# A change to a kernel

A Trainium2 kernel in raw Bass. Each change is traced through the code before it is run; then its result is given, and at the end why.

## The inputs

From the reference program:

~~~python
kernel_name = 'mk_cond_resid_d2_seqx_r2_8d4c5d'
~~~

The reference program's inputs, by name, type and shape:

~~~text
x: float32 [8, 1024, 512]
itok_BxS_0_999: int32 [8, 1024]
itok_BxS_0_4: int32 [8, 1024]
cond_512: float32 [8, 256]
cond_64: float32 [8, 64]
fside_Bx32_0: float32 [8, 32]
mask_BxS_ik0: int32 [8, 1024]
L0_cond_pw_g: float32 [500, 512]
L0_cond_pw_b: float32 [500, 512]
L0_cond_cp_g: float32 [5, 512]
L0_cond_cp_b: float32 [5, 512]
L0_cond_tm_g: float32 [5, 512]
L0_cond_tm_b: float32 [5, 512]
L0_cond_ms_g: float32 [3, 512]
L0_cond_ms_b: float32 [3, 512]
L0_cond_mem_W1: float32 [256, 512]
L0_cond_mem_b1: float32 [512]
L0_cond_mem_W2: float32 [512, 512]
L0_cond_mem_b2: float32 [512]
L0_cond_mem_g: float32 [512]
L0_cond_mem_be: float32 [512]
L0_cond_noi_W1: float32 [64, 512]
L0_cond_noi_b1: float32 [512]
L0_cond_noi_W2: float32 [512, 512]
L0_cond_noi_b2: float32 [512]
L0_cond_noi_g: float32 [512]
L0_cond_noi_be: float32 [512]
L0_cond_res_W1: float32 [32, 512]
L0_cond_res_b1: float32 [512]
L0_cond_res_W2: float32 [512, 512]
L0_cond_res_b2: float32 [512]
L0_cond_res_g: float32 [512]
L0_cond_res_be: float32 [512]
L0_cond_int_W1: float32 [3072, 512]
L0_cond_int_b1: float32 [512]
L0_cond_int_W2: float32 [512, 512]
L0_cond_int_b2: float32 [512]
L0_cond_int_g: float32 [512]
L0_cond_int_be: float32 [512]
L0_cond_aw: float32 [6]
L1_cond_weight: float32 [512, 512]
L1_cond_bias: float32 [512]
L1_cond_affine_w: float32 [512, 256]
L1_cond_affine_b: float32 [512]
~~~

## The kernel

This version passes the check below. Parts that the changes do not touch are left out, as marked.

~~~python
from contextlib import ExitStack
import concourse.bass as bass
from concourse import mybir
F32 = mybir.dt.float32
F32R = mybir.dt.float32r
I32 = mybir.dt.int32
U16 = mybir.dt.uint16
ALU = mybir.AluOpType
ACT = mybir.ActivationFunctionType
AX = mybir.AxisListType
P = 128
D = 512
C = D // P
BATCH, SEQ = 8, 1024
TOKENS = BATCH * SEQ
TILES = TOKENS // P
GROUP = 512
TPG = GROUP // P
GROUPS = TOKENS // GROUP
KINDS, SCALES = 5, 3
QUAD = 32
TROWS = 3 * QUAD
HALF = P // 2
EPS = 1e-5
DEMOD_EPS = 1e-8
CLAMP = 256.0
GAIN = 1.0 / 16.0
MAGIC = 1597463007.0
COL_G, COL_BE, COL_B2, COL_BIAS, COL_AFFB, COL_B1 = range(6)
GBUF, GCBUF = 3, 1
# ... lines 31 to 39 left out
def build(nc, x, x_turned, sel, idx_pw, idx_k, pw_table, cp_table, mlp_x, mem_w1, noi_res_w1, mlp_w2, mlp_rows, row_src,
          tab_src, int_w1, int_w2, cols_in, b2_row, aw, weight_t, affine_t, eye, sel_cmp, out):
    with ExitStack() as ctx:
        def sb(name, shape, dt=F32):
            return ctx.enter_context(nc.sbuf_tensor(name, shape, dt))
        def sem(name):
            return ctx.enter_context(nc.semaphore(name))
        wname = ("t", "s", "h", "x", "w2", "l1")
        rname = ("a", "b", "c")
        with ExitStack() as before:
            def early(name, shape):
                return before.enter_context(nc.sbuf_tensor(name, shape, F32))[:]
# ... lines 52 to 116 left out
        pre = ctx.enter_context(nc.psum_tensor("pre", [P, C, GROUP], F32))
        uy = ctx.enter_context(nc.psum_tensor("uy", [P, 2, GROUP], F32))
        turn = ctx.enter_context(nc.psum_tensor("turn", [P, 2, GROUP], F32))
# ... lines 120 to 150 left out
        v_done, rows_hi, rows_ready, b_used = sem("v_done"), sem("rows_hi"), sem("rows_ready"), sem("b_used")
        sq_added, sq_folded, sum_hi, sum_lo, var_read, root_ready = (
            sem(n) for n in ("sq_added", "sq_folded", "sum_hi", "sum_lo", "var_read", "root_ready"))
        t_raw, t_hi, t_lo, t_used = sem("t_raw"), sem("t_hi"), sem("t_lo"), sem("t_used")
        s_raw, s_hi, s_lo, s_used = sem("s_raw"), sem("s_hi"), sem("s_lo"), sem("s_used")
# ... lines 156 to 164 left out
        def after(eng, s, n):
            if n > 0:
                eng.wait_ge(s, n)
        def filled(eng, *use):
            eng.wait_ge(turn_filled, use_of[use] + 1)
            return turn[:, use_of[use] % 2, :]
        def u_use(i, o):
            return 8 * i + o - (C if i == GROUPS - 1 else 0)
        def y_use(i, o):
            return 8 * i + C + o + (C if i == GROUPS - 2 else 0)
        def y_place(i, o):
            return tmp["b"][:, o, :] if i == GROUPS - 2 else ug[:, o, :]
        def x1_ring(i):
            return "c" if i == GROUPS - 1 else "a"
# ... lines 179 to 188 left out
        def xt_tile(t):
            return x_stage[t] if t in x_stage else xt[:, t % 2, :]
        def xt_arrived(eng, t):
            if t in x_stage:
                eng.wait_ge(ld[f"x{t}"], 16)
            else:
                eng.wait_ge(xt_loaded[t % 2], 16 * (t // 2 + 1 - (t > 3)))
        def gb_slot(t):
            return t - (t > 3)
        def gb_tile(t):
            return gb_stage if t == 3 else gb[:, gb_slot(t) % GBUF]
        def gb_sem(t):
            return ld["gb3"] if t == 3 else gb_loaded[gb_slot(t) % GBUF]
        def gb_arrived(eng, t):
            eng.wait_ge(gb_sem(t), 16 if t == 3 else 16 * (gb_slot(t) // GBUF + 1))
        def gc_tile(t):
            return gc_stage[t] if t in gc_stage else gc[:, t % GCBUF, :]
        def gc_sem(t):
            return ld[f"gc{t}"] if t in gc_stage else gc_loaded[t % GCBUF]
        def gc_arrived(eng, t):
            eng.wait_ge(gc_sem(t), 16 if t < 3 else 16 * (t - 1))
        h_high = lo["c"][:].rearrange("p j (c t) -> p j c t", c=C)
        h_rest = hi["c"][:].rearrange("p j (c t) -> p j c t", c=C)
        def apart(t):
            return gb_tile(t)[:, 0, :].bitcast(U16)
        def turned(t):
            i, j = t // TPG, t % TPG
            place = whole["b"][:, j + 1, :] if j < 2 or (j == 2 and i > 1) else tmp["c"][:, j, :]
            return place.bitcast(U16)
        def turn_landed(eng, t):
            eng.wait_ge(halves_turned[t % TPG], 16 * (t // TPG))
        def xT_arrived(eng, i, c):
            eng.wait_ge(xT_loaded[i % 2][c], 16 * (i // 2 + 1))
# ... lines 222 to 225 left out
            def put(name, place, source):
                sp.dma_start(place, source).then_inc(ld[name], 16)
            def square(w):
                return w.rearrange("(c p) d -> p c d", p=P)
            def w1_part(k):
                return square(int_w1[k * D:(k + 1) * D, :])
            def put_part(n, k, part):
                some = C // len(w_loaded[n])
                sp.dma_start(raw_w[n][:, part * some:(part + 1) * some, :], w1_part(k)[:, part * some:(part + 1) * some, :]).then_inc(
                    w_loaded[n][part], 16)
            def load_xt(t):
                if t > 3:
                    sp.wait_ge(a1_done, t - 3 if t < 6 else t - 1)
                sp.dma_start(xt_tile(t), x[t * P:(t + 1) * P, :]).then_inc(xt_loaded[t % 2], 16)
            def load_xT(i, c):
                if i > 1:
                    sp.wait_ge(out_stored[c], 16 * (i - 1))
                sp.dma_start(xT[:, i % 2, c, :], x_turned[c * P:(c + 1) * P, i * GROUP:(i + 1) * GROUP]).then_inc(
                    xT_loaded[i % 2][c], 16)
            def load_sel(i):
                after(sp, rows_ready, i)
                sp.dma_start(sel_in[:], sel[:, i * GROUP:(i + 1) * GROUP]).then_inc(sel_loaded, 16)
            def store(i, c):
                sp.wait_ge(y_done, i * C + c + 1)
                sp.dma_start(out[c * P:(c + 1) * P, i * GROUP:(i + 1) * GROUP], xT[:, i % 2, c, :]).then_inc(out_stored[c], 16)
            def turn_tile(t):
                i, j = t // TPG, t % TPG
                sp.wait_ge(halves_apart, t - TPG + 1)
                if j < 2 or (j == 2 and i > 1):
                    sp.wait_ge(pre_ready, i * C)
                else:
                    sp.wait_ge(u_ready, i * C)
                sp.dma_start_transpose(turned(t).rearrange("p (g k) -> p g k", k=P), apart(t)).then_inc(halves_turned[j], 16)
            def turn_rows(i):
                sp.wait_ge(e_ready, (i + 1) * TPG)
                sp.wait_ge(x1_raw, (i - 1) * C)
                sp.dma_start_transpose(numbers_turned.rearrange("p (g k) -> p g k", k=P), numbers_apart).then_inc(rows_turned, 16)
# ... lines 263 to 340 left out
        def _(pool):
# ... lines 342 to 355 left out
            def gather_gc(t):
                if t > 2:
                    pool.wait_ge(q_done, 1 if t == 3 else t)
                pool.indirect_dma_start(gc_tile(t), None, cp_table,
                                        bass.IndirectOffsetOnAxis(k_ids[:, t:t + 1], 0)).then_inc(gc_sem(t), 16)
            def rstd_x(t):
                if t >= 4:
                    pool.wait_ge(a_done, t - 3)
                pool.wait_ge(x_var, t + 1)
                nc.gpsimd.tensor_tensor(stat[:, t % 4, 0:1], vex[:, t % 4, :], half[:], ALU.pow).then_inc(x_rstd, 1)
            def rstd_a(t):
                pool.wait_ge(a_var, t + 1)
                after(pool, gate_done, t - 1)
                nc.gpsimd.tensor_tensor(ra[:, t % 2, :], vea[:, t % 2, :], half[:], ALU.pow).then_inc(a_rstd, 1)
            def low_h_weights(c):
                pool.wait_ge(hi_done["h"], c + 1)
                nc.gpsimd.tensor_tensor(w_lo["h"][:, c, :], raw_w["h"][:, c, :], w_hi["h"][:, c, :].bitcast(F32),
                                        ALU.subtract).then_inc(lo_done["h"], 1)
# ... lines 374 to 408 left out
            for i in range(1, GROUPS):
                f = (i + 1) * TPG
                more = i + 1 < GROUPS
                gather_gb(f - 1)
                gather_gc(f - 1)
                rstd_a(f - 1)
                if more:
                    gather_gb(f)
                    gather_gb(f + 1)
# ... lines 418 to 431 left out
        def _(act):
            def put(name, place, source):
                act.dma_start(place, source).then_inc(ld[name], 16)
            def high(n, c, scale):
                act.wait_ge(w_loaded[n][c * len(w_loaded[n]) // C], 16)
                nc.scalar.activation(w_hi[n][:, c, :], raw_w[n][:, c, :], ACT.Copy, scale=scale).then_inc(hi_done[n], 1)
            def table_high(n):
                act.wait_ge(ld[f"tab_{n}"], 16)
                nc.scalar.activation(tab[n][:], tab_raw[n], ACT.Copy).then_inc(tab_hi[n], 1)
            def gate(t):
                act.wait_ge(q_done, t + 1)
                act.wait_ge(a_rstd, t + 1)
                nc.scalar.activation(gb_tile(t)[:, 1, :], gb_tile(t)[:, 0, :], ACT.Copy, scale=ra[:, t % 2, :]).then_inc(gate_done, 1)
            def split_t(i, c):
                act.wait_ge(t_raw, i * C + c + 1)
                nc.scalar.activation(hi["a"][:, c, :], tmp["a"][:, c, :], ACT.Copy).then_inc(t_hi, 1)
            def split_s(i, c):
                act.wait_ge(s_raw, i * C + c + 1)
                if i and 0 < c < 3 + (i > 1):
                    act.wait_ge(halves_joined, (i - 1) * TPG + c)
                nc.scalar.activation(hi["b"][:, c, :], tmp["b"][:, c, :], ACT.Copy).then_inc(s_hi, 1)
            def part_halves(t):
                act.wait_ge(gate_done, t + 1)
                nc.scalar.activation(apart(t).rearrange("p (s d) -> p s d", s=2), gb_tile(t)[:, 1, :].bitcast(U16).rearrange("p (d s) -> p s d", s=2),
                                     ACT.Copy).then_inc(halves_apart, 1)
            def join_halves(t):
                turn_landed(act, t)
                act.wait_ge(u_ready, t // TPG * C)
                nc.scalar.activation(whole["c"][:, t % TPG, :].bitcast(U16).rearrange("p (d s) -> p s d", s=2),
                                     turned(t).rearrange("p (s d) -> p s d", s=2), ACT.Copy).then_inc(halves_joined, 1)
            def split_h(i, j):
                if i == 0:
                    src = filled(act, "h", i, j)
                else:
                    act.wait_ge(halves_joined, (i - 1) * TPG + j + 1)
                    src = whole["c"][:, j, :]
                nc.scalar.activation(lo["c"][:, j, :], src, ACT.Copy).then_inc(h_hi, 1)
            def split_x(i, c):
                xT_arrived(act, i, c)
                act.wait_ge(s_used, i * C + c + 1)
                nc.scalar.activation(hi["b"][:, c, :], xT[:, i % 2, c, :], ACT.Copy).then_inc(x_hi, 1)
            def join_rows(i):
                act.wait_ge(rows_turned, 16 * (i - 1))
                src = numbers_turned[0:TROWS].rearrange("p (j s k) -> p j s k", j=TPG, s=2)
                nc.scalar.activation(numbers_apart[0:TROWS].rearrange("p (j k s) -> p j s k", j=TPG, s=2), src, ACT.Copy).then_inc(rows_joined, 1)
            def split_rows(i):
                act.wait_ge(v_done, i + 1)
                after(act, b_used, i)
                nc.scalar.activation(rows[0:TROWS, :], sel_in[:].bitcast(F32), ACT.Copy).then_inc(rows_hi, 1)
            def hidden(i, o):
                act.wait_ge(pre_ready, i * C + o + 1)
                act.wait_ge(h_used, (i + 1) * C)
                nc.scalar.activation(tmp["c"][:, o, :], pre[:, o, :], ACT.Silu, bias=biasc[:, o, i // 2:i // 2 + 1]).then_inc(hid_raw, 1)
                act.wait_ge(hid_raw, i * C + o + 1)
                nc.scalar.activation(hi["c"][:, o, :], tmp["c"][:, o, :], ACT.Copy).then_inc(hid_hi, 1)
            def u_out(i, o):
                act.wait_ge(u_ready, i * C + o + 1)
                if o < 3:
                    after(act, root_ready, i)
                else:
                    act.wait_ge(sq_added, 3 * i + 1)
                nc.scalar.activation(sq[o], uy[:, u_use(i, o) % 2, :], ACT.Square, bias=b2c[:, 0, o:o + 1]).then_inc(sq_done, 1)
                after(act, y_done, min(i - 1, GROUPS - 3) * C + o + 1)
                nc.scalar.activation(ug[:, o, :], uy[:, o % 2, :], ACT.Identity, bias=b2c[:, 1, o:o + 1],
                                     scale=cols[:, COL_G, o:o + 1]).then_inc(uy_read, 1)
            def split_sum(i):
                act.wait_ge(sq_folded, i + 1)
                nc.scalar.activation(sum_r[0:HALF, 0, :], sq0[0:HALF, :], ACT.Copy).then_inc(sum_hi, 1)
            def read_var(i):
                bank = filled(act, "var", i)
                nc.scalar.activation(sq[2], bank, ACT.Copy).then_inc(var_read, 1)
            def add_be(i, c):
                act.wait_ge(x_lo, i * C + c + 1)
                nc.scalar.activation(xT[:, i % 2, c, :], xT[:, i % 2, c, :], ACT.Identity, bias=cols[:, COL_BE, c:c + 1]).then_inc(xbe_done, 1)
            def split_x1(i, c):
                act.wait_ge(x1_raw, i * C + c + 1)
                if i + 1 < GROUPS:
                    act.wait_ge(t_used, (i + 1) * C + c + 1)
                else:
                    act.wait_ge(u_ready, GROUPS * C)
                nc.scalar.activation(hi[x1_ring(i)][:, c, :], xT[:, i % 2, c, :], ACT.Copy, scale=style[:, c, i // 2:i // 2 + 1]).then_inc(x1_hi, 1)
            def y_out(i, o):
                act.wait_ge(y_ready, i * C + o + 1)
                act.wait_ge(x1_raw, i * C + o + 1)
                if i == GROUPS - 2:
                    act.wait_ge(pre_ready, GROUPS * C)
                bank = pre[:, o, :] if i == GROUPS - 1 else uy[:, o % 2, :]
                nc.scalar.activation(y_place(i, o), bank, ACT.Identity, bias=cols[:, COL_BIAS, o:o + 1],
                                     scale=dcoef[:, o, i // 2:i // 2 + 1]).then_inc(uy_read, 1)
# ... lines 521 to 554 left out
            nc.scalar.activation(mh[TROWS:P, :], uy[TROWS:P, 0, :], ACT.Copy).then_inc(mlp_act, 1)
            split_s(0, 2)
            split_h(0, 0)
            high("s", 3, wsm[:, 5:6])
            act.wait_ge(mlp1_add, 1)
            nc.scalar.activation(mh[0:TROWS, :], mh[0:TROWS, :], ACT.Silu).then_inc(mlp_act, 1)
            gate(1)
            split_s(0, 3)
            split_h(0, 1)
            gate(2)
            act.wait_ge(w_loaded["h"][0], 16)
            nc.scalar.activation(raw_w["h"], raw_w["h"], ACT.Copy, scale=wsm[:, 0:1]).then_inc(h_scaled, 1)
            act.wait_ge(h_scaled, 1)
            split_h(0, 2)
            for c in range(C):
                high("h", c, 1.0)
            gate(3)
            act.wait_ge(ld["row"], 16)
            nc.scalar.activation(row_hi, row_raw.rearrange("p (n c r) -> p n c r", n=3, c=C), ACT.Copy).then_inc(row_hi_done, 1)
            split_h(0, 3)
            split_x(0, 0)
            split_x(0, 1)
            split_x(0, 2)
            split_x(0, 3)
            act.wait_ge(mlp2_mm, 1)
            act.wait_ge(ld["w_r"], 16)
            nc.scalar.activation(wsum, wr_in, ACT.Copy, scale=wsm[:, 4:5]).then_inc(wr_scaled, 1)
            act.wait_ge(wx_sum, 1)
            nc.scalar.activation(w_hi["x"][:], wsum, ACT.Copy).then_inc(hi_done["x"], 1)
            act.wait_ge(batch_mm, 1)
            nc.scalar.activation(mh[0:TROWS, :], uy[0:TROWS, 0, :], ACT.Copy).then_inc(batch_copied, 1)
            act.wait_ge(w2_mean, 1)
            act.wait_ge(lo_done["x"], 1)
            for c in range(C):
                nc.scalar.activation(w_hi["w2"][:, c, :], raw_w["w2"][:, c, :], ACT.Identity, bias=ssum[:, c:c + 1]).then_inc(hi_done["w2"], 1)
            act.wait_ge(table_mm, 1)
            nc.scalar.activation(brow_lo, uy[QUAD:2 * QUAD, 1, :], ACT.Copy).then_inc(low_copied, 1)
            gate(4)
            act.wait_ge(bias_ready, 1)
            hidden(0, 0)
            act.wait_ge(ld["w_l1"], 16)
            nc.scalar.activation(squares, raw_w["l1"], ACT.Square).then_inc(l1_sq, 1)
            hidden(0, 1)
            hidden(0, 2)
            filled(act, "batch")
            nc.scalar.activation(mh, filled(act, "dsum"), ACT.Copy).then_inc(dsum_copied, 1)
            for c in range(2):
                nc.scalar.activation(w_hi["l1"][:, c, :], raw_w["l1"][:, c, :], ACT.Copy).then_inc(hi_done["l1"], 1)
            hidden(0, 3)
            for c in range(2, C):
                nc.scalar.activation(w_hi["l1"][:, c, :], raw_w["l1"][:, c, :], ACT.Copy).then_inc(hi_done["l1"], 1)
            split_rows(1)
            gate(5)
            part_halves(4)
            act.wait_ge(b2_ready, 1)
            filled(act, "dcoef")
            u_out(0, 0)
            split_t(1, 0)
            u_out(0, 1)
            part_halves(5)
            add_be(0, 0)
            split_t(1, 1)
            add_be(0, 1)
            u_out(0, 2)
            for i in range(1, GROUPS):
                n, more = i + 1, i + 1 < GROUPS
                t = i * TPG
                u_out(i - 1, 3)
                split_t(i, 2)
                join_halves(t)
                split_t(i, 3)
                split_sum(i - 1)
                split_s(i, 0)
                if i == 1:
                    gate(t + 2)
                    part_halves(t + 2)
                split_h(i, 0)
                join_halves(t + 1)
                split_s(i, 1)
                read_var(i - 1)
                split_h(i, 1)
                if i == 1:
                    add_be(0, 2)
                else:
                    join_halves(t + 2)
                split_s(i, 2)
                gate(t + 3)
                part_halves(t + 3)
                if i == 1:
                    add_be(0, 3)
                    split_s(i, 3)
                    join_halves(t + 2)
                    split_h(i, 2)
                else:
                    split_h(i, 2)
                    split_s(i, 3)
                join_halves(t + 3)
                split_h(i, 3)
                for c in range(C):
                    split_x1(i - 1, c)
                for c in range(C):
                    split_x(i, c)
                if more:
                    y_out(i - 1, 0)
                add_be(i, 0)
                if more:
                    y_out(i - 1, 1)
                    gate(n * TPG)
                    y_out(i - 1, 2)
                    part_halves(n * TPG)
                    y_out(i - 1, 3)
                hidden(i, 0)
                if more:
                    gate(n * TPG + 1)
                    part_halves(n * TPG + 1)
                hidden(i, 1)
                add_be(i, 1)
                hidden(i, 2)
                if more:
                    join_rows(n)
                add_be(i, 2)
                hidden(i, 3)
                if more:
                    split_rows(n)
                u_out(i, 0)
                add_be(i, 3)
                if more:
                    gate(n * TPG + 2)
                u_out(i, 1)
                if more:
                    split_t(n, 0)
                    part_halves(n * TPG + 2)
                u_out(i, 2)
                if more:
                    split_t(n, 1)
            i = GROUPS - 1
            u_out(i, 3)
            y_out(i - 1, 0)
            y_out(i - 1, 1)
            split_x1(i, 0)
            split_x1(i, 1)
            y_out(i - 1, 2)
            split_x1(i, 2)
            y_out(i - 1, 3)
            split_x1(i, 3)
            for o in range(C):
                y_out(i, o)
        @block.vector
        def _(dve):
            steps = [0]
            def link(ins):
                steps[0] += 1
                ins.then_inc(step, 1)
                dve.wait_ge(step, steps[0])
            def low(n, c, scale):
                dve.wait_ge(hi_done[n], c + 1)
                nc.vector.scalar_tensor_tensor(out=w_lo[n][:, c, :], in0=raw_w[n][:, c, :], scalar=scale, in1=w_hi[n][:, c, :].bitcast(F32),
                                               op0=ALU.mult, op1=ALU.subtract).then_inc(lo_done[n], 1)
            def low_table(n):
                dve.wait_ge(tab_hi[n], 1)
                q = slice(QUAD, 2 * QUAD)
                nc.vector.tensor_tensor(tab[n][q, :], tab_raw[n][q, :], tab[n][q, :].bitcast(F32), ALU.subtract).then_inc(tab_ready[n], 1)
            def x_moment(t):
                xt_arrived(dve, t)
                link(nc.vector.bn_stats(raw6[:, 0, :], xt_tile(t)))
                link(nc.vector.bn_aggr(mvx[:, t % 4, :], raw6[:, 0, :]))
                nc.vector.tensor_scalar(vex[:, t % 4, :], mvx[:, t % 4, 1:2], EPS, None, ALU.add).then_inc(x_var, 1)
            def expand_stat(t):
                dve.wait_ge(x_rstd, t + 1)
                link(nc.vector.scalar_tensor_tensor(out=stat[:, t % 4, 1:2], in0=mvx[:, t % 4, 0:1], scalar=-1.0, in1=stat[:, t % 4, 0:1],
                                                    op0=ALU.mult, op1=ALU.mult))
                if TPG <= t < 3 * TPG:
                    dve.wait_ge(turn_filled, use_of["rows", t // TPG - 1] + 1)
                if t < 2 * TPG:
                    src = stat[:, t % 4, :].unsqueeze(1).unsqueeze(3).to_broadcast([P, 3, 4, 8])
                    nc.vector.tensor_copy(expand[:, t % 4], src).then_inc(e_ready, 1)
                else:
                    src = stat[:, t % 4, :].bitcast(U16).rearrange("p (q s) -> p s q", s=2)
                    src = src.unsqueeze(2).unsqueeze(4).to_broadcast([P, 2, 4, 4, 8])
                    place = numbers_apart[:, t % 4 * 2 * P:(t % 4 + 1) * 2 * P]
                    nc.vector.tensor_copy(place.rearrange("p (s n q k) -> p s n q k", s=2, n=4, q=4), src).then_inc(e_ready, 1)
            def first_norm(t):
                dve.wait_ge(x_rstd, t + 1)
                gb_arrived(dve, t)
                g, b = gb_tile(t)[:, 0, :], gb_tile(t)[:, 1, :]
                nc.vector.scalar_tensor_tensor(out=g, in0=xt_tile(t), scalar=mvx[:, t % 4, 0:1], in1=g,
                                               op0=ALU.subtract, op1=ALU.mult).then_inc(a1_done, 1)
                dve.wait_ge(a1_done, t + 1)
                nc.vector.scalar_tensor_tensor(out=g, in0=g, scalar=stat[:, t % 4, 0:1], in1=b,
                                               op0=ALU.mult, op1=ALU.add).then_inc(a_done, 1)
                dve.wait_ge(a_done, t + 1)
                link(nc.vector.bn_stats(raw6[:, 1, :], g))
                link(nc.vector.bn_aggr(mva[:, t % 2, :], raw6[:, 1, :]))
                after(dve, a_rstd, t - 1)
                nc.vector.tensor_scalar(vea[:, t % 2, :], mva[:, t % 2, 1:2], EPS, None, ALU.add).then_inc(a_var, 1)
            def second_norm(t):
                gc_arrived(dve, t)
                g = gb_tile(t)[:, 0, :]
                nc.vector.scalar_tensor_tensor(out=g, in0=g, scalar=mva[:, t % 2, 0:1], in1=gc_tile(t),
                                               op0=ALU.subtract, op1=ALU.mult).then_inc(q_done, 1)
            def pick_rows(i):
                if i < 2:
                    numbers = filled(dve, "rows", i)[0:TROWS, :]
                else:
                    dve.wait_ge(rows_joined, i - 1)
                    numbers = sq12[0:TROWS, 1, :]
                dve.wait_ge(sel_loaded, 16 * (i + 1))
                nc.vector.scalar_tensor_tensor(out=sel_in[:].bitcast(F32), in0=sel_in[:], scalar=cmp[:, 0:1], in1=numbers,
                                               op0=ALU.is_equal, op1=ALU.mult).then_inc(v_done, 1)
            def low_rows(i):
                dve.wait_ge(rows_hi, i + 1)
                q = slice(2 * QUAD, TROWS)
                nc.vector.tensor_tensor(rows[q, :], sel_in[q, :].bitcast(F32), rows[q, :].bitcast(F32), ALU.subtract).then_inc(rows_ready, 1)
            def make_t(i, c):
                bank = filled(dve, "gt", i, c)
                xT_arrived(dve, i, c)
                if i == 0:
                    dve.wait_ge(vmat_ready, 1)
                elif i == 1:
                    dve.wait_ge(t_used, C)
                else:
                    dve.wait_ge(y_ready, (i - 1) * C)
                nc.vector.tensor_tensor(tmp["a"][:, c, :], bank, xT[:, i % 2, c, :], ALU.mult).then_inc(t_raw, 1)
            def low_t(i, c):
                dve.wait_ge(t_hi, i * C + c + 1)
                nc.vector.tensor_tensor(lo["a"][:, c, :], tmp["a"][:, c, :], hi["a"][:, c, :].bitcast(F32), ALU.subtract).then_inc(t_lo, 1)
            def make_s(i, c):
                bank = filled(dve, "gs", i, c)
                xT_arrived(dve, i, c)
                after(dve, pre_ready, i * C)
                nc.vector.tensor_tensor(tmp["b"][:, c, :], bank, xT[:, i % 2, c, :], ALU.mult).then_inc(s_raw, 1)
            def low_s(i, c):
                dve.wait_ge(s_hi, i * C + c + 1)
                nc.vector.tensor_tensor(lo["b"][:, c, :], tmp["b"][:, c, :], hi["b"][:, c, :].bitcast(F32), ALU.subtract).then_inc(s_lo, 1)
            def low_h(i, j):
                src = filled(dve, "h", i, j) if i == 0 else whole["c"][:, j, :]
                dve.wait_ge(h_hi, i * TPG + j + 1)
                nc.vector.tensor_tensor(hi["c"][:, j, :], src, lo["c"][:, j, :].bitcast(F32), ALU.subtract).then_inc(h_lo, 1)
            def low_x(i, c):
                dve.wait_ge(x_hi, i * C + c + 1)
                nc.vector.tensor_tensor(lo["b"][:, c, :], xT[:, i % 2, c, :], hi["b"][:, c, :].bitcast(F32), ALU.subtract).then_inc(x_lo, 1)
            def low_hid(i, o):
                dve.wait_ge(hid_hi, i * C + o + 1)
                nc.vector.tensor_tensor(lo["c"][:, o, :], tmp["c"][:, o, :], hi["c"][:, o, :].bitcast(F32), ALU.subtract).then_inc(hid_lo, 1)
            def add_square(i, k):
                dve.wait_ge(sq_done, i * C + k + 1)
                after(dve, sq_added, 3 * i + k - 1)
                if k < 3:
                    nc.vector.tensor_tensor(sq0[:], sq0[:], sq[k], ALU.add).then_inc(sq_added, 1)
                else:
                    nc.vector.scalar_tensor_tensor(out=sq0[:], in0=sq[k], scalar=C * EPS, in1=sq0[:],
                                                   op0=ALU.add, op1=ALU.add).then_inc(sq_added, 1)
            def fold_sum(i):
                dve.wait_ge(sq_added, 3 * i + 3)
                nc.vector.tensor_tensor(sq0[0:HALF, :], sq0[0:HALF, :], sq0[HALF:P, :], ALU.add).then_inc(sq_folded, 1)
            def low_sum(i):
                dve.wait_ge(sum_hi, i + 1)
                nc.vector.tensor_tensor(sum_r[HALF:P, 0, :], sq0[0:HALF, :], sum_r[0:HALF, 0, :].bitcast(F32), ALU.subtract).then_inc(sum_lo, 1)
            def begin_root(v, y, h):
                link(nc.vector.tensor_scalar(y.bitcast(I32), v.bitcast(I32), -0.5, MAGIC, ALU.mult, ALU.add))
                link(nc.vector.tensor_tensor(h, y, y, ALU.mult))
                link(nc.vector.tensor_tensor(h, v, h, ALU.mult))
                link(nc.vector.scalar_tensor_tensor(out=h, in0=h, scalar=-10.0 / 3.0, in1=h, op0=ALU.add, op1=ALU.mult))
            def end_root(v, y, h):
                link(nc.vector.scalar_tensor_tensor(out=y, in0=h, scalar=5.0, in1=y, op0=ALU.add, op1=ALU.mult))
                link(nc.vector.tensor_tensor(h, y, y, ALU.mult))
                link(nc.vector.scalar_tensor_tensor(out=h, in0=h, scalar=-27.0 / 1024.0, in1=v, op0=ALU.mult, op1=ALU.mult))
                return nc.vector.scalar_tensor_tensor(out=y, in0=h, scalar=9.0 / 16.0, in1=y, op0=ALU.add, op1=ALU.mult)
            def find_root(i, between):
                dve.wait_ge(var_read, i + 1)
                begin_root(sq[2], root[:], sq0[:])
                between()
                end_root(sq[2], root[:], sq0[:]).then_inc(root_ready, 1)
            def make_x1(i, c):
                dve.wait_ge(uy_read, u_use(i, c) + 1)
                if i + 1 < GROUPS:
                    dve.wait_ge(root_ready, i + 1)
                    rstd = root[:]
                else:
                    rstd = filled(dve, "root", i)
                link(nc.vector.tensor_tensor(ug[:, c, :], ug[:, c, :], rstd, ALU.mult))
                dve.wait_ge(xbe_done, i * C + c + 1)
                nc.vector.tensor_tensor(xT[:, i % 2, c, :], ug[:, c, :], xT[:, i % 2, c, :], ALU.add).then_inc(x1_raw, 1)
            def low_x1(i, c):
                dve.wait_ge(x1_hi, i * C + c + 1)
                nc.vector.scalar_tensor_tensor(out=lo[x1_ring(i)][:, c, :], in0=xT[:, i % 2, c, :], scalar=style[:, c, i // 2:i // 2 + 1],
                                               in1=hi[x1_ring(i)][:, c, :].bitcast(F32), op0=ALU.mult, op1=ALU.subtract).then_inc(x1_lo, 1)
            def all_x1(i):
                make_x1(i, 0)
                make_x1(i, 1)
                low_x1(i, 0)
                make_x1(i, 2)
                low_x1(i, 1)
                make_x1(i, 3)
                low_x1(i, 2)
                low_x1(i, 3)
            def finish(i, o):
                dve.wait_ge(uy_read, y_use(i, o) + 1)
                place = y_place(i, o)
                link(nc.vector.tensor_scalar(place, place, CLAMP, -CLAMP, ALU.min, ALU.max))
                nc.vector.tensor_tensor(xT[:, i % 2, o, :], place, xT[:, i % 2, o, :], ALU.add).then_inc(y_done, 1)
            nc.vector.memset(tmp["a"][:, 0, 0:2], 1.0 / D).then_inc(vmat_set, 1)
            link(nc.vector.memset(stat[:, :, 2:3], 1.0))
            link(nc.vector.memset(stat[:, :, 3:4], 0.0))
            x_moment(0)
            x_moment(1)
            expand_stat(0)
            x_moment(2)
            expand_stat(1)
            dve.wait_ge(ld["aw"], 16)
            link(nc.vector.tensor_reduce(soft[:, 2, 1:2], soft[:, 0, :], AX.X, ALU.max))
            nc.vector.tensor_scalar(soft[:, 2, 0:1], soft[:, 2, 1:2], -1.0, None, ALU.mult).then_inc(aw_max, 1)
            x_moment(3)
            expand_stat(2)
            dve.wait_ge(aw_exp, 1)
            link(nc.vector.tensor_reduce(soft[:, 2, 2:3], soft[:, 1, :], AX.X, ALU.add))
            nc.vector.reciprocal(soft[:, 2, 3:4], soft[:, 2, 2:3]).then_inc(aw_ready, 1)
            expand_stat(3)
            dve.wait_ge(aw_ready, 1)
            nc.vector.tensor_scalar(wsm, soft[:, 1, :], soft[:, 2, 3:4], None, ALU.mult).then_inc(aw_ready, 1)
            dve.wait_ge(ld["cmp"], 16)
            pick_rows(0)
            low_table("t")
            low_rows(0)
            dve.wait_ge(aw_ready, 2)
            make_t(0, 0)
            make_t(0, 1)
            low("t", 0, wsm[:, 1:2])
            low_t(0, 0)
            make_t(0, 2)
            low("t", 1, wsm[:, 1:2])
            low_t(0, 1)
            low_table("s")
            make_t(0, 3)
            low("t", 2, wsm[:, 1:2])
            low_t(0, 2)
            low("t", 3, wsm[:, 1:2])
            low_t(0, 3)
            make_s(0, 0)
            first_norm(0)
            make_s(0, 1)
            low("s", 0, wsm[:, 5:6])
            low_s(0, 0)
            second_norm(0)
            make_s(0, 2)
            low("s", 1, wsm[:, 5:6])
            low_s(0, 1)
            first_norm(1)
            dve.wait_ge(mlp1_mm, 1)
            dve.wait_ge(ld["mrows"], 16)
            nc.vector.tensor_tensor(mh[0:TROWS, :], uy[0:TROWS, 0, :], mrows[:, 0, :], ALU.add).then_inc(mlp1_add, 1)
            second_norm(1)
            low_h(0, 0)
            low("s", 2, wsm[:, 5:6])
            low_s(0, 2)
            first_norm(2)
            make_s(0, 3)
            low("s", 3, wsm[:, 5:6])
            low_s(0, 3)
            second_norm(2)
            bank = filled(dve, "mlp_h").rearrange("p (c r) -> p c r", c=C)
            nc.vector.tensor_copy(mhT, bank[:, :, 0:TROWS]).then_inc(mlp_hT, 1)
            dve.wait_ge(ld["cols"], 16)
            nc.vector.scalar_tensor_tensor(out=style[:], in0=bank[:, :, TROWS:TROWS + BATCH], scalar=GAIN,
                                           in1=cols[:, COL_AFFB, :].unsqueeze(2).to_broadcast([P, C, BATCH]),
                                           op0=ALU.mult, op1=ALU.add).then_inc(style_ready, 1)
            low_h(0, 1)
            first_norm(3)
            second_norm(3)
            low_h(0, 2)
            low_h(0, 3)
            dve.wait_ge(style_ready, 1)
            style4 = style[:].unsqueeze(2).to_broadcast([P, C, 4, BATCH])
            nc.vector.tensor_tensor(sstyle.rearrange("p c (r b) -> p c r b", b=BATCH), style4, style4, ALU.mult).then_inc(style_ready, 1)
            dve.wait_ge(mlp2_mm, 1)
            link(nc.vector.tensor_tensor(mh[0:TROWS, :], uy[0:TROWS, 0, :], mrows[:, 1, :], ALU.add))
            link(nc.vector.bn_stats(raw6[0:TROWS, 2, :], mh[0:TROWS, :]))
            link(nc.vector.bn_aggr(crow[0:TROWS, 0:2], raw6[0:TROWS, 2, :]))
            nc.vector.tensor_scalar(crow[0:TROWS, 2:3], crow[0:TROWS, 1:2], EPS, None, ALU.add).then_inc(c_var, 1)
            for c in range(C):
                low_x(0, c)
            dve.wait_ge(c_rs, 1)
            link(nc.vector.tensor_scalar(mh[0:TROWS, :], mh[0:TROWS, :], crow[0:TROWS, 0:1], crow[0:TROWS, 3:4], ALU.subtract, ALU.mult))
            link(nc.vector.tensor_tensor(mh[0:TROWS, :], mh[0:TROWS, :], mrows[:, 2, :], ALU.mult))
            nc.vector.tensor_tensor(mh[0:TROWS, :], mh[0:TROWS, :], mrows[:, 3, :], ALU.add).then_inc(c_ready, 1)
            dve.wait_ge(wr_scaled, 1)
            dve.wait_ge(ld["w_m"], 16)
            link(nc.vector.scalar_tensor_tensor(out=wsum.rearrange(flat), in0=wm_in.rearrange(flat), scalar=wsm[:, 2:3],
                                                in1=wsum.rearrange(flat), op0=ALU.mult, op1=ALU.add))
            bank = filled(dve, "mlp_c")
            for m in range(3):
                quad = slice(QUAD * m, QUAD * (m + 1))
                src = bank[:, 0:C * TROWS].rearrange("p (c r) -> p c r", c=C)[:, :, quad]
                nc.vector.tensor_scalar(mhT[:, :, quad], src, wsm[:, 2 + m:3 + m], None, ALU.mult).then_inc(cT_ready, 1)
            x_moment(4)
            dve.wait_ge(ld["w_n"], 16)
            nc.vector.scalar_tensor_tensor(out=wsum.rearrange(flat), in0=wn_in.rearrange(flat), scalar=wsm[:, 3:4],
                                           in1=wsum.rearrange(flat), op0=ALU.mult, op1=ALU.add).then_inc(wx_sum, 1)
            dve.wait_ge(ld["w_w2"], 16)
            link(nc.vector.tensor_reduce(ssum[:], raw_w["w2"], AX.X, ALU.add))
            nc.vector.tensor_scalar(ssum[:], ssum[:], -1.0 / D, None, ALU.mult).then_inc(w2_mean, 1)
            x_moment(5)
            expand_stat(4)
            expand_stat(5)
            dve.wait_ge(batch_mm, 1)
            dve.wait_ge(hi_done["x"], 1)
            nc.vector.tensor_tensor(w_lo["x"][:].rearrange(flat), wsum.rearrange(flat), w_hi["x"][:].bitcast(F32).rearrange(flat),
                                    ALU.subtract).then_inc(lo_done["x"], 1)
            first_norm(4)
            second_norm(4)
            dve.wait_ge(table_mm, 1)
            dve.wait_ge(low_copied, 1)
            link(nc.vector.tensor_tensor(brow, uy[0:QUAD, 1, :], brow_lo, ALU.add))
            link(nc.vector.tensor_copy(tab["b"][0:QUAD, :], brow))
            link(nc.vector.tensor_copy(tab["b"][2 * QUAD:TROWS, :], brow))
            nc.vector.tensor_tensor(tab["b"][QUAD:2 * QUAD, :], brow, tab["b"][0:QUAD, :].bitcast(F32), ALU.subtract).then_inc(tab_ready["b"], 1)
            bank = filled(dve, "batch")
            nc.vector.tensor_tensor(biasc[:], bank[:, 0:C * QUAD].rearrange("p (c r) -> p c r", c=C)[:, :, 0:BATCH],
                                    cols[:, COL_B1, :].unsqueeze(2).to_broadcast([P, C, BATCH]), ALU.add).then_inc(bias_ready, 1)
            first_norm(5)
            second_norm(5)
            x_moment(6)
            x_moment(7)
            expand_stat(6)
            for c in range(C):
                dve.wait_ge(hi_done["w2"], c + 1)
                nc.vector.scalar_tensor_tensor(out=w_lo["w2"][:, c, :], in0=raw_w["w2"][:, c, :], scalar=ssum[:, c:c + 1],
                                               in1=w_hi["w2"][:, c, :].bitcast(F32), op0=ALU.add, op1=ALU.subtract).then_inc(lo_done["w2"], 1)
            expand_stat(7)
            dve.wait_ge(ld["b2"], 16)
            link(nc.vector.bn_stats(raw6[:, 2, :], b2_in))
            link(nc.vector.bn_aggr(bmv[:], raw6[:, 2, :]))
            link(nc.vector.tensor_scalar(b2c[:, 0, :], cols[:, COL_B2, :], bmv[:, 0:1], None, ALU.subtract))
            nc.vector.tensor_tensor(b2c[:, 1, :], b2c[:, 0, :], cols[:, COL_G, :], ALU.mult).then_inc(b2_ready, 1)
            low_hid(0, 0)
            low_hid(0, 1)
            low_hid(0, 2)
            pick_rows(1)
            low_hid(0, 3)
            low_rows(1)
            bank = filled(dve, "dcoef")
            nc.vector.tensor_scalar(small[:, 1], bank[:, 0:C * QUAD].rearrange("p (c r) -> p c r", c=C)[:, :, 0:BATCH], DEMOD_EPS, None,
                                    ALU.add).then_inc(dco_in, 1)
            make_t(1, 0)
            low("l1", 0, 1.0)
            low_t(1, 0)
            low("l1", 1, 1.0)
            add_square(0, 1)
            make_t(1, 1)
            low("l1", 2, 1.0)
            low_t(1, 1)
            first_norm(6)
            second_norm(6)
            add_square(0, 2)
            make_t(1, 2)
            low("l1", 3, 1.0)
            for i in range(1, GROUPS):
                n, more = i + 1, i + 1 < GROUPS
                f = n * TPG
                low_t(i, 2)
                add_square(i - 1, 3)
                fold_sum(i - 1)
                make_t(i, 3)
                make_s(i, 0)
                low_sum(i - 1)
                low_t(i, 3)
                low_s(i, 0)
                make_s(i, 1)
                first_norm(f - 1)
                low_s(i, 1)
                low_h(i, 0)
                make_s(i, 2)
                second_norm(f - 1)
                low_h(i, 1)
                make_s(i, 3)
                if i > 1:
                    low_h(i, 2)
                low_s(i, 2)
                low_s(i, 3)
                if i == 1:
                    dve.wait_ge(dco_in, 1)
                    begin_root(small[:, 1], dcoef[:], small[:, 0])
                    link(end_root(small[:, 1], dcoef[:], small[:, 0]))
                    low_h(i, 2)
                if more:
                    x_moment(f)
                find_root(i - 1, lambda: low_h(i, 3))
                all_x1(i - 1)
                for c in range(C):
                    low_x(i, c)
                if more:
                    x_moment(f + 1)
                    expand_stat(f)
                    expand_stat(f + 1)
                    first_norm(f)
                    finish(i - 1, 0)
                    second_norm(f)
                    first_norm(f + 1)
                    x_moment(f + 2)
                    finish(i - 1, 1)
                    second_norm(f + 1)
                    x_moment(f + 3)
                    expand_stat(f + 2)
                    expand_stat(f + 3)
                    finish(i - 1, 2)
                    finish(i - 1, 3)
                low_hid(i, 0)
                low_hid(i, 1)
                if more:
                    pick_rows(n)
                low_hid(i, 2)
                low_hid(i, 3)
                if more:
                    low_rows(n)
                    first_norm(f + 2)
                    make_t(n, 0)
                    second_norm(f + 2)
                    low_t(n, 0)
                add_square(i, 1)
                if more:
                    make_t(n, 1)
                    low_t(n, 1)
                add_square(i, 2)
                if more:
                    make_t(n, 2)
            i = GROUPS - 1
            add_square(i, 3)
            bank = filled(dve, "var", i)
            nc.vector.tensor_copy(last_var, bank[:, 0:TPG]).then_inc(var_read, 1)
            finish(i - 1, 0)
            dve.wait_ge(last_rstd, 1)
            nc.vector.scalar_tensor_tensor(out=last_diag, in0=ident.unsqueeze(1).to_broadcast([P, TPG, P]), scalar=float(D),
                                           in1=last_root.unsqueeze(2).to_broadcast([P, TPG, P]), op0=ALU.mult,
                                           op1=ALU.mult).then_inc(last_scaled, 1)
            all_x1(i)
            for o in range(1, C):
                finish(i - 1, o)
            for o in range(C):
                finish(i, o)
        @block.tensor
        def _(pe):
            place = [0]
            def fill(*use):
                k = place[0]
                assert uses[k] == use, (uses[k], use)
                place[0] += 1
                if k >= 2:
                    pe.wait_ge(*last_read(uses[k - 2]))
                return turn[:, k % 2, :]
            def transposes(bank, src, rows_in, width):
                for c in range(C):
                    last = pe.transpose(bank[:, c * width:c * width + rows_in], src[:, c * P:(c + 1) * P], ident[0:rows_in, 0:rows_in])
                last.then_inc(turn_filled, 1)
            def rows_in(i):
                bank = fill("rows", i)
                for j in range(TPG):
                    pe.wait_ge(e_ready, i * TPG + j + 1)
                    src = expand[:, j].rearrange("p q s k -> p (q s k)")
                    last = pe.transpose(bank[0:TROWS, j * P:(j + 1) * P], src, ident)
                last.then_inc(turn_filled, 1)
            def gain(which, i, c):
                bank = fill("g" + which, i, c)
                pe.wait_ge(rows_ready, i + 1)
                if i == 0:
                    pe.wait_ge(tab_ready[which], 1)
                pe.matmul(bank, tab[which][:, c * P:(c + 1) * P], rows[:], start=True, stop=True).then_inc(turn_filled, 1)
            def turn_h(i, j):
                bank = fill("h", i, j)
                t = i * TPG + j
                pe.wait_ge(gate_done, t + 1)
                transposes(bank, gb_tile(t)[:, 1, :], P, P)
            def variance(i):
                bank = fill("var", i)
                pe.wait_ge(sum_lo, i + 1)
                pe.matmul(bank, vmat[:, 0:1].to_broadcast([P, P]), sum_r[:, 0, :], start=True, stop=True).then_inc(turn_filled, 1)
            def by_chunk(n, i, c, high, rest, hi_sem, hi_n, lo_sem, lo_n, used, first=False):
                if i == 0:
                    pe.wait_ge(hi_done[n], c + 1)
                pe.wait_ge(hi_sem, hi_n)
                for o in range(C):
                    if first:
                        after(pe, hid_raw, (i - 1) * C + o + 1)
                    pe.matmul(pre[:, o, :], w_hi[n][:, c, o * P:(o + 1) * P], high, start=first, stop=False)
                if i == 0:
                    pe.wait_ge(lo_done[n], c + 1)
                for o in range(C):
                    pe.matmul(pre[:, o, :], w_lo[n][:, c, o * P:(o + 1) * P], high, start=False, stop=False)
                pe.wait_ge(lo_sem, lo_n)
                for o in range(C):
                    last = pe.matmul(pre[:, o, :], w_hi[n][:, c, o * P:(o + 1) * P], rest, start=False, stop=False)
                last.then_inc(used, 1)
            def unit_t(i, c):
                by_chunk("t", i, c, hi["a"][:, c, :], lo["a"][:, c, :], t_hi, i * C + c + 1, t_lo, i * C + c + 1, t_used, first=c == 0)
            def unit_s(i, c):
                by_chunk("s", i, c, hi["b"][:, c, :], lo["b"][:, c, :], s_hi, i * C + c + 1, s_lo, i * C + c + 1, s_used)
            def unit_h(i, c):
                by_chunk("h", i, c, h_high[:, :, c, :], h_rest[:, :, c, :], h_hi, (i + 1) * TPG, h_lo, (i + 1) * TPG, h_used)
            def offsets(i):
                for o in range(C):
                    last = pe.matmul(pre[:, o, :], tab["b"][:, o * P:(o + 1) * P], rows[:], start=False, stop=False)
                last.then_inc(b_used, 1)
            def first_offsets():
                pe.wait_ge(tab_ready["b"], 1)
                for o in range(C):
                    last = pe.matmul(pre[:, o, :], tab["b"][:, o * P:(o + 1) * P], rows[:], start=False, stop=o < 2)
                    if o < 2:
                        last.then_inc(pre_ready, 1)
                last.then_inc(b_used, 1)
            def unit_x(i, o):
                if i == 0 and o == 0:
                    pe.wait_ge(lo_done["x"], 1)
                cut = slice(o * P, (o + 1) * P)
                for c in range(C):
                    pe.wait_ge(x_lo, i * C + c + 1)
                    pe.matmul(pre[:, o, :], w_hi["x"][:, c, cut], hi["b"][:, c, :], start=False, stop=False)
                    pe.matmul(pre[:, o, :], w_lo["x"][:, c, cut], hi["b"][:, c, :], start=False, stop=False)
                    last = pe.matmul(pre[:, o, :], w_hi["x"][:, c, cut], lo["b"][:, c, :], start=False, stop=c == C - 1 and (i > 0 or o > 1))
                if i or o > 1:
                    last.then_inc(pre_ready, 1)
            def uy_bank(k):
                if k < 2:
                    pe.wait_ge(*((batch_copied, 1), (tab_ready["b"], 1))[k])
                else:
                    pe.wait_ge(uy_read, k - 1)
                return uy[:, k % 2, :]
            def unit_u(i, o):
                if i == 0 and o == 0:
                    pe.wait_ge(lo_done["w2"], C)
                cut = slice(o * P, (o + 1) * P)
                bank = uy_bank(u_use(i, o))
                for c in range(C):
                    pe.wait_ge(hid_hi, i * C + c + 1)
                    pe.matmul(bank, w_hi["w2"][:, c, cut], hi["c"][:, c, :], start=c == 0, stop=False)
                    pe.matmul(bank, w_lo["w2"][:, c, cut], hi["c"][:, c, :], start=False, stop=False)
                    pe.wait_ge(hid_lo, i * C + c + 1)
                    last = pe.matmul(bank, w_hi["w2"][:, c, cut], lo["c"][:, c, :], start=False, stop=c == C - 1)
                last.then_inc(u_ready, 1)
            def unit_y(i, o):
                if i == 0 and o == 0:
                    pe.wait_ge(lo_done["l1"], C)
                cut = slice(o * P, (o + 1) * P)
                bank = uy_bank(y_use(i, o))
                for c in range(C):
                    pe.wait_ge(x1_hi, i * C + c + 1)
                    pe.matmul(bank, w_hi["l1"][:, c, cut], hi["a"][:, c, :], start=c == 0, stop=False)
                    pe.matmul(bank, w_lo["l1"][:, c, cut], hi["a"][:, c, :], start=False, stop=False)
                    pe.wait_ge(x1_lo, i * C + c + 1)
                    last = pe.matmul(bank, w_hi["l1"][:, c, cut], lo["a"][:, c, :], start=False, stop=c == C - 1)
                last.then_inc(y_ready, 1)
            def last_variance():
                bank = fill("var", GROUPS - 1)
                pe.wait_ge(sq_added, 3 * GROUPS)
                for j in range(TPG):
                    last = pe.matmul(bank[:, j:j + 1], sq0[:, j * P:(j + 1) * P], vmat[:, 0:1].bitcast(F32), start=True, stop=True)
                last.then_inc(turn_filled, 1)
            def spread_root():
                bank = fill("root", GROUPS - 1)
                pe.wait_ge(last_scaled, 1)
                pe.matmul(bank, vmat[:, 0:1].bitcast(F32).to_broadcast([P, P]), last_diag.rearrange("p j t -> p (j t)"),
                          start=True, stop=True).then_inc(turn_filled, 1)
# ... lines 1215 to 1264 left out
            def batch_cols():
                bank = fill("batch")
                pe.wait_ge(batch_copied, 1)
                for o in range(C):
                    last = pe.matmul(bank[:, o * QUAD:(o + 1) * QUAD], mh[0:TROWS, o * P:(o + 1) * P], fold[0:TROWS, :], start=True, stop=True)
                last.then_inc(turn_filled, 1)
            def demod_rows():
                bank = fill("dsum")
                pe.wait_ge(l1_sq, 1)
                pe.wait_ge(style_ready, 2)
                for c in range(C):
                    last = pe.matmul(bank[QUAD * c:QUAD * (c + 1), :], sstyle[:, c, :], squares[:, c, :], start=True, stop=True)
                last.then_inc(turn_filled, 1)
            def demod_cols():
                bank = fill("dcoef")
                pe.wait_ge(dsum_copied, 1)
                for o in range(C):
                    last = pe.matmul(bank[:, o * QUAD:(o + 1) * QUAD], mh[:, o * P:(o + 1) * P], fold, start=True, stop=True)
                last.then_inc(turn_filled, 1)
# ... lines 1284 to 1330 left out
            for i in range(1, GROUPS):
                n, more = i + 1, i + 1 < GROUPS
                unit_t(i, 0)
                gain("t", i, 3)
# ... lines 1335 to 1345 left out
                for c in range(C):
                    unit_h(i, c)
                if more:
                    for o in range(C):
                        unit_y(i - 1, o)
                for o in range(C):
                    unit_x(i, o)
                for o in range(C):
                    unit_u(i, o)
                    if more and o > 0:
                        gain("t", n, o - 1)
            i = GROUPS - 1
# ... lines 1358 to 1366 left out
def kernel(**inputs):
# ... lines 1368 to 1373 left out
    def by_tile(ids):
        return ids.reshape(TILES, P).T
    def by_feature(row):
        return row.reshape(C, P).T
# ... lines 1378 to 1402 left out
    arrays = {
# ... lines 1404 to 1421 left out
        "eye": np.concatenate([np.eye(P, dtype=f32), np.tile(np.eye(QUAD, dtype=f32), (C, 1))], 1), "sel_cmp": cmp,
# ... lines 1423 to 1425 left out
    args = [nc.dram_tensor(k, v.shape, mybir.dt.from_np(v.dtype), kind="ExternalInput").ap() for k, v in arrays.items()]
    args.append(nc.dram_tensor("out_turned", (D, TOKENS), F32, kind="ExternalOutput").ap())
# ... lines 1428 to 1431 left out
~~~

## The check

Each version is built for the chip and then run in the instruction-level simulator with its race detector on. The run must end, and the outputs must be finite and agree with the reference within bounds. A version can fail by a data race, a semaphore race, a deadlock, NaN or inf, wrong values, a read of memory that it has not written, or a refusal by the build. The simulator fills memory that was never written with NaN and refuses most reads of bytes that still belong to an earlier tile. The race detector takes semaphore waits and drains, with what follows from them, as order. Queue order serves between TensorE's matmuls and transposes, except in the row-tile case below; on another engine it does not order a compute instruction's write after an earlier compute instruction's read, whatever the distance. It also counts as data races, when nothing orders them, two engines on one PSUM bank and 32-partition quadrant, reads included; two matmuls from different row tiles of one tiling mode into one bank and quadrant; and two Pool instructions in which different Q7 cores both read or both write the same 16 partitions, the cores being counted from each operand's start partition. A wait on an engine's compute instruction covers its earlier compute instructions. Most reads of SBUF or PSUM bytes last written under another tensor's name are refused, padding included.

## Change 1, to the kernel above

~~~diff
--- before.py
+++ after.py
@@ -672,16 +672,15 @@
                 hidden(i, 2)
                 if more:
                     join_rows(n)
+                hidden(i, 3)
                 add_be(i, 2)
-                hidden(i, 3)
                 if more:
                     split_rows(n)
                 u_out(i, 0)
                 add_be(i, 3)
+                u_out(i, 1)
                 if more:
                     gate(n * TPG + 2)
-                u_out(i, 1)
-                if more:
                     split_t(n, 0)
                     part_halves(n * TPG + 2)
                 u_out(i, 2)
@@ -807,6 +806,7 @@
             def fold_sum(i):
                 dve.wait_ge(sq_added, 3 * i + 3)
                 nc.vector.tensor_tensor(sq0[0:HALF, :], sq0[0:HALF, :], sq0[HALF:P, :], ALU.add).then_inc(sq_folded, 1)
+                dve.wait_ge(sq_folded, i + 1)
             def low_sum(i):
                 dve.wait_ge(sum_hi, i + 1)
                 nc.vector.tensor_tensor(sum_r[HALF:P, 0, :], sq0[0:HALF, :], sum_r[0:HALF, 0, :].bitcast(F32), ALU.subtract).then_inc(sum_lo, 1)
@@ -1012,14 +1012,14 @@
                 n, more = i + 1, i + 1 < GROUPS
                 f = n * TPG
                 low_t(i, 2)
+                make_t(i, 3)
+                make_s(i, 0)
                 add_square(i - 1, 3)
                 fold_sum(i - 1)
-                make_t(i, 3)
-                make_s(i, 0)
+                low_t(i, 3)
                 low_sum(i - 1)
-                low_t(i, 3)
+                make_s(i, 1)
                 low_s(i, 0)
-                make_s(i, 1)
                 first_norm(f - 1)
                 low_s(i, 1)
                 low_h(i, 0)
@@ -1060,11 +1060,10 @@
                     finish(i - 1, 3)
                 low_hid(i, 0)
                 low_hid(i, 1)
-                if more:
-                    pick_rows(n)
                 low_hid(i, 2)
                 low_hid(i, 3)
                 if more:
+                    pick_rows(n)
                     low_rows(n)
                     first_norm(f + 2)
                     make_t(n, 0)
@@ -1074,9 +1073,9 @@
                 if more:
                     make_t(n, 1)
                     low_t(n, 1)
-                add_square(i, 2)
                 if more:
                     make_t(n, 2)
+                add_square(i, 2)
             i = GROUPS - 1
             add_square(i, 3)
             bank = filled(dve, "var", i)
~~~

### Trace

1. Hunks in order.
 - ACT steady loop: `hidden(i, 3)` moves ahead of `add_be(i, 2)`, and `u_out(i, 1)` ahead of `gate(n * TPG + 2)`. These touch tmp["c"], hi["c"], xT, sq, ug, hid_raw, hid_hi, xbe_done, sq_done, uy_read.
 - `fold_sum` gains `dve.wait_ge(sq_folded, i + 1)`.
 - DVE loop head: `make_t(i, 3)` and `make_s(i, 0)` precede `add_square(i - 1, 3)`; `low_t(i, 3)` precedes `low_sum`; `make_s(i, 1)` precedes `low_s(i, 0)`.
 - `pick_rows(n)` moves after `low_hid(i, 3)`.
 - `add_square(i, 2)` moves after `make_t(n, 2)`.

2. ACT: can `hidden(i, 3)` or the later `add_be(i, 2)` stall? `hidden` needs `pre_ready` i*4+4 and `h_used`, both from earlier PE work. `add_be(i, 2)` needs `x_lo` i*4+3, made before `low_hid`. `xbe_done` is still counted in c order, and `make_x1(i, 2)` reads it in the next trip. The in-place xT write still follows `low_x` through `x_lo`. Closed.

3. ACT: `u_out(i, 1)` before the gate. It needs `u_ready` 4i+2 and `y_done` for `finish(i - 1, 1)`, which DVE issues before `low_hid`. `unit_u(i, 1)` is use 8i+1 and needs `uy_read` 8i, already met by the four `y_out(i - 1, o)`. The gate's q_done comes from `second_norm(f + 2)`, which waits on no later ACT work. The order among `uy_read` increments is unchanged. At i=15 (`more` false) the sequence is the same as before.

4. Is the new wait reachable? In trip i=1, `fold_sum(0)` raises `sq_folded` to 1 and waits for 1; in trip 15, `fold_sum(14)` makes 15 and waits for 15. It waits on its own, only increment.

5. Why the wait matters: fold reads `sq0[0:HALF, :]` and `sq0[HALF:P, :]`, starting in quadrants 0 and 2. The Trainium skill's VectorE page says a later instruction with two SBUF inputs sharing the second input's quadrant can hang with it if no wait lies between. The next instruction is now `low_t(i, 3)`, whose in1 `hi["a"]` spans all partitions, including 64–127. Its own `t_hi` wait need not cover fold. The added `sq_folded` wait does, before `low_t` is issued.

6. Does advancing `make_t(i, 3)` and `make_s(i, 0)` starve something? Trip i=1: `make_t(1, 3)` needs gain t 3, issued after `unit_t(1, 0)`, whose t_lo is already made; it also needs `t_used` 4. `u_out(0, 3)` on ACT needs only `sq_added` 1, from `add_square(0, 1)`, already done. For trip 8, it needs `sq_added` 22, given by `add_square(7, 1)` in the prior trip. So nothing here waits on `add_square(i - 1, 3)`, whose later consumer is `split_sum`.

7. `low_t(i, 3)` before `low_sum`: ACT runs `split_t(i, 3)` before `split_sum(i - 1)`, so `t_hi` arrives without `low_sum`. `low_sum` still waits `sum_hi`, which follows `sq_folded`.

8. `make_s(i, 1)` before `low_s(i, 0)`: does PE need `s_lo` before filling that gain? The gain's place relative to `unit_s(i, 0)` lies in omitted lines 1335–1345, and `last_read` is omitted. This stays open. A printed hint: group 0 runs `make_s(0, 1)` before `low_s(0, 0)`, and t gains 0–2 are issued ahead of their units. The buffers themselves are separate chunks of tmp["b"], guarded by `pre_ready`.

9. `pick_rows(n)`: `low_hid(i, 3)` needs `hidden(i, 3)`, before `split_rows(n)` on ACT, so no cycle forms. Its read of `sq12[0:TROWS, 1, :]` raises `v_done`; `split_rows` waits that before ACT reaches the later `u_out` writes of sq. `unit_u(i, 0)` needs no new rows; gain t(n, 0) follows `unit_u(i, 1)` and waits `rows_ready`.

10. `add_square(i, 2)` after `make_t(n, 2)`: that gain follows `unit_u(i, 3)`, which needs `uy_read` 8i+2, met once `u_out(i, 1)` has been read. Neither needs `add_square(i, 2)`. `u_out(i, 3)` needs 3i+1 only, from `add_square(i, 1)`. `add_square(i, 3)` then waits 3i+2 and fold 3i+3, so sq0 stays ordered. At i=15, 1, 2, 3 run consecutively and `last_variance` waits 48.

11. No race, cycle or numeric change appears in printed lines. The residual risk is the PE position of gain s 1. The riskiest new adjacency is fold followed by `low_t(i, 3)`, closed by `dve.wait_ge(sq_folded, i + 1)`. The forecast is a pass.

Verdict before the run: it passes the check (chance of passing: 85 in 100).

### Result

The version passed the check. It also gave the right result on a Trainium2 chip.

## Why change 1 passed

A near version failed with a data race:

~~~text
RaceCondition: Serialization hazard (Vector (DVE) instruction with SBUF inputs in different quadrants then Vector (DVE) read through the second SBUF read interface): the earlier instruction is DVE instruction #181 and engine DVE is only synchronized with DVE instructions through #180 when the current instruction issues; the earlier instruction's two SBUF tensor inputs start in different quadrants (groups of 32 partitions), the current one has two SBUF tensor inputs or may run in a two-port perf mode (trn2: and reads a quadrant of the earlier one's second input), and the engine does not wait until it is empty before any instruction after the earlier one, the current one included: it can hang. [cut]
~~~

From that version to this one:

~~~diff
--- before.py
+++ after.py
@@ -807,4 +807,5 @@
                 dve.wait_ge(sq_added, 3 * i + 3)
                 nc.vector.tensor_tensor(sq0[0:HALF, :], sq0[0:HALF, :], sq0[HALF:P, :], ALU.add).then_inc(sq_folded, 1)
+                dve.wait_ge(sq_folded, i + 1)
             def low_sum(i):
                 dve.wait_ge(sum_hi, i + 1)
@@ -1017,7 +1018,7 @@
                 fold_sum(i - 1)
                 low_t(i, 3)
-                low_s(i, 0)
                 low_sum(i - 1)
                 make_s(i, 1)
+                low_s(i, 0)
                 first_norm(f - 1)
                 low_s(i, 1)
~~~

The riskiest spot is the order `fold_sum(i - 1)` then `low_t(i, 3)`. The fold reads `sq0[0:HALF, :]` and `sq0[HALF:P, :]`, so its two SBUF inputs start in quadrants 0 and 2. `low_t` also has two SBUF inputs, and its second, `hi["a"]`, spans partitions 0–127 and so shares the fold's quadrants 2 and 3. The Trainium skill's VectorE page gives this pair as one that can hang on trn2 if no wait, drain or held instruction intervenes. Both inputs of `low_t` start in the quadrant of the fold's first input, and the two outputs start in the same quadrant, so `low_t` is not held.

Its `t_hi` wait leads back only to `make_t(i, 3)`, now issued before the fold. The added `dve.wait_ge(sq_folded, i + 1)` closes the gap.

The near version lacks that line. Its message says DVE is synchronized only through #180 and blames #181, which has inputs in different quadrants. Counted through the printed DVE code with the waits left out, #181 is `fold_sum(0)` and #180 is `add_square(0, 3)`, whose `sq_added` it awaits. The part of the message shown does not name the later instruction; `low_t(1, 3)` is the first that follows the fold.

In the starting kernel `make_t` and `make_s` follow the fold. Each has one PSUM input and one SBUF input, in a `tensor_tensor` without a two-port mode. Then `low_sum` waits on `sum_hi`, which `split_sum` raises after `sq_folded`, so `low_t` was covered.

The trace in hindsight. Step 5 decided it: it found the quadrant pair, saw that `t_hi` does not cover the fold, and named the closing wait.

Step 3 is false at i=15 only. "use 8i+1 and needs `uy_read` 8i" would give 121 and 120; `u_use(15, 1)` is 117 and needs 116, met by `u_out(14, 3)`, not by "the four `y_out(i - 1, o)`", whose uses for group 14 start at 120. There its `y_done` wait names `finish(13, 1)`, not `finish(i - 1, 1)`. Step 2's "in the next trip" also fails at i=15 only: `make_x1(15, 2)` runs after the loop.

Step 8 rested on left-out lines; the pass settles that the place of s gain 1 causes no deadlock in this version.

To carry over. When Vector instructions are reordered, check what now follows an instruction whose two SBUF inputs start in different quadrants: a later one whose own second SBUF input, or whose input in a two-port mode, touches a quadrant of that second input needs a wait or an explicit drain that covers the earlier one, unless it or an instruction between the two is held.
